# A change to a kernel

A Trainium2 kernel in raw Bass. Each change is traced through the code before it is run; then its result is given, and at the end why.

## The inputs

From the reference program:

~~~python
kernel_name = 'mk_seq_postln_d2_jaxref_r8_61a16f'
~~~

The reference program's inputs, by name, type and shape:

~~~text
L0_attn_hidden_states: float32 [4, 1024, 128]
L0_attn_Wq: float32 [128, 128]
L0_attn_Wk: float32 [128, 128]
L0_attn_Wv: float32 [128, 128]
L0_attn_conv_q: float32 [128, 4]
L0_attn_conv_k: float32 [128, 4]
L0_attn_conv_v: float32 [128, 4]
L0_attn_Wb: float32 [4, 128]
L0_attn_Wmix: float32 [4, 128]
L0_attn_norm_w: float32 [32]
L0_attn_Wo: float32 [128, 128]
L0_ffn_router_w: float32 [8, 128]
L0_ffn_w1: float32 [8, 256, 128]
L0_ffn_w2: float32 [8, 128, 256]
L1_attn_a_param: float32 [128]
L1_attn_w_in: float32 [8, 16, 16]
L1_attn_w_a: float32 [8, 16, 16]
L1_ffn_w1_w: float32 [512, 128]
L1_ffn_w1_s: float32 [512]
L1_ffn_w2_w: float32 [512, 128]
L1_ffn_w2_s: float32 [512]
L1_ffn_h1_w: float32 [512, 512]
L1_ffn_h1_s: float32 [512]
L1_ffn_h2_w: float32 [512, 512]
L1_ffn_h2_s: float32 [512]
L1_ffn_w3_w: float32 [128, 512]
L1_ffn_w3_s: float32 [128]
~~~

## The kernel

This version passes the check below. Parts that the changes do not touch are left out, as marked.

~~~python
from contextlib import ExitStack
import numpy as np
import concourse.bass as bass
import concourse.mybir as mybir
from concourse.alu_op_type import AluOpType as ALU
F32 = mybir.dt.float32
F32R = mybir.dt.float32r
U32 = mybir.dt.uint32
ACT = mybir.ActivationFunctionType
AX = mybir.AxisListType
B, L, D = 4, 1024, 128
NH, DK, C = 4, 32, 32
TOK = 128
NT = L // TOK
W = B * TOK
CN = TOK // C
CT = B * CN
NC = NT * CT
TAPS = 4
HALO = TAPS - 1
E, HID = 8, 256
# ... lines 22 to 24 left out
LN_EPS, RMS_EPS, L2_EPS = 1e-5, 1e-5, 1e-6
WF = 2 * FF + 2 * FC * FF + FC * 128
# ... lines 27 to 34 stand in the diff
C_ID, C_MEAN, C_HEAD, C_CAUSAL, C_EYE, C_SEL = 0, 128, 256, 384, 416, 448
N_CONST = C_SEL + E
V_S1, V_S2, V_HS1, V_HS2, V_S3, V_NORM, V_AP = 0, 4, 8, 12, 16, 17, 18
V_EPS, V_L2E, N_VEC = 19, 20, 21
def build(nc, io):
    ctx = ExitStack()
    with ctx:
# ... lines 42 to 88 left out
        pk = sb("pk", [128, CT, NPACK, C])
# ... lines 90 to 95 left out
        ws = [sb("ws0", [128, PIECE])]
        tb = sb("tb", [128, B, CN, C])
        texp = sb("texp", [128, 2, B, NH, C])
        spread = sb("spread", [128, 8, NH, C])
        sexp = sb("sexp", [128, B, NH, DK])
        qpc = sb("qpc", [128, B, 2, C])
# ... lines 102 to 106 left out
        wmh = sb("wmh", [128, WM], F32R); wml = sb("wml", [128, WM], F32R)
        wfh = sb("wfh", [128, WF], F32R);
        at_wfl = top[0]
        wfl = sb("wfl", [128, WF], F32R)
        assert top[0] <= nc.sbuf_usable_end, top[0]
        wqkv = over("wqkv", [128, 3, 128], F32, temps)
        conv = over("conv", [128, 3, TAPS, 128], F32, temps + 2048)
# ... lines 114 to 120 stand in the diff
        ttps = [over("ttp", [128, 2 * CT, C], F32, at_fa + 12288), over("ttp3", [128, 2 * CT, C], F32, at_xth)]
        ws.append(over("ws1", [128, PIECE], F32, temps + 6144))
# ... lines 123 to 125 left out
        pk1, pk2 = (over(n, [128, CT, NPACK, C], F32, at) for n, at in (("pk1", i1), ("pk2", at_fb)))
# ... lines 127 to 131 left out
        kspread = [[spread[:, :, :, :], texp[:, :, :, :, :].rearrange("p s b h c -> p (s b) h c")],
                   [gb[:, :, :].rearrange("p s (g h c) -> p (s g) h c", h=NH, c=C),
# ... lines 134 to 150 stand in the diff
            beta_proj qkv_proj qkv_act sq_done ss_done rs_ln rs_act kq_done kt_done vt_done kexp_done gram_done
            bt_ready beta_tmp beta_tok_done gram_read
# ... lines 153 to 160 left out
        S = {n: sem(n) for n in names}
# ... lines 162 to 173 left out
        V, A, P, G = nc.vector, nc.scalar, nc.tensor, nc.gpsimd
# ... lines 175 to 184 left out
        LN_EXP = "natural_log_exp_and_others"
# ... lines 186 to 196 left out
        def steps(half):
            return range(0, 16) if half == 0 else range(16, C - 1)
        def pack_slot(t):
            return 0 if t == 0 else 1 if t in (1, 3) else 2
        def schedule(eng, dense, tails):
# ... lines 202 to 208 left out
            with eng.Fori(2, NT - 2) as t:
                tails(t - 1, t, t + 1, t - 2)
                dense(t + 1, t + 2, t - 1)
            tails(NT - 3, NT - 2, NT - 1, NT - 4)
            dense(NT - 1, None, NT - 3)
            tails(NT - 2, NT - 1, None, NT - 3)
            dense(None, None, NT - 2)
            tails(NT - 1, None, None, NT - 2)
            dense(None, None, NT - 1)
            tails(None, None, None, NT - 1)
        @block.sync
        def _(sp):
            def load_x(t):
                sp.dma_start(xt[:, :, :], io["xh"][:, bass.ds(t * B, B), :]).then_inc(S["x_in"], 16)
            def load_tb(t):
                sp.dma_start(tb[:, :, :, :].rearrange("p b n c -> p (b n) c"),
                             io["tt"][:, bass.ds(t * CT, CT), :]).then_inc(S["tb_in"], 16)
            def load_tile(t):
                sp.wait_ge(*after("o_ready", t))
                sp.dma_start(pk[:, :, 1:, :], io["pack"][:, bass.ds(t * CT, CT), :, :]).then_inc(S["pk_loaded"], 16)
                load_tb(t)
                sp.wait_ge(S["wo_done"], t)
                load_x(t)
            def store_out(t):
                sp.wait_ge(*after("x4", t + 1))
                sp.dma_start(io["out"][:, bass.ds(t * W, W)], f1[:, :]).then_inc(S["out_stored"], 16)
            def load_xs(t):
                need(sp, "beta_proj", t)
                need(sp, "xt_ready", t)
                sp.dma_start(xs[:, :, :], io["xh"][:, t * B:(t + 1) * B, :]).then_inc(S["xs_in"], 16)
            def load_piece(p):
# ... lines 240 to 248 stand in the diff
                need(sp, "vt_done", t + 1)
                need(sp, "pk_stored", 16 * (t - 1))
                sp.dma_start(io["pack"][:, t * CT:(t + 1) * CT, :, :], pks[t][:, :, 1:, :]).then_inc(S["pk_stored"], 16)
            def store_tt(p):
                need(sp, "t_ready", p + 1)
                need(sp, "tt_stored", 16 * p)
                sp.dma_start(io["tt"][:, 2 * p * CT:2 * (p + 1) * CT, :], ttps[p // 3][:, :, :]).then_inc(S["tt_stored"], 16)
            sp.dma_start(wqkv[:, :, :], io["wqkv"]).then_inc(S["conv_in"], 16)
            sp.dma_start(conv[:, :, :, :], io["conv"]).then_inc(S["conv_in"], 16)
            load_xs(0)
            sp.dma_start(wsm[:, :, :], io["wsm"]).then_inc(S["w_in"], 16)
            sp.dma_start(vec[:, :], io["vec"]).then_inc(S["w_in"], 16)
            sp.dma_start(cst[:, :], io["cst"]).then_inc(S["cst_in"], 16)
            sp.dma_start(wr[:, :], io["wr"]).then_inc(S["fw_in"], 16)
            sp.dma_start(iota[:, :], io["iota"]).then_inc(S["fw_in"], 16)
            for p in PIECES[0]:
                load_piece(p)
            load_x(0)
            load_xs(1)
            for t in range(LEAD - 1):
                load_xs(t + 2)
                for p in PIECES[t + 1]:
                    load_piece(p)
                if t:
# ... lines 273 to 293 stand in the diff
                        sp.wait_ge(S["pk_stored"], 16 * (a + 1))
                    load_tile(a + 1)
# ... lines 296 to 309 stand in the diff
            sp.wait_ge(*after("out_stored", 16 * NT))
        @block.tensor
        def _(pe):
# ... lines 313 to 320 left out
            def beta(t):
                pe.wait_ge(S["xs_in"], 16 * t + 16)
                if t < LEAD:
                    need(pe, "bt_ready", t)
                    bk = 3
                else:
                    need(pe, "gram_read", 2 * t)
                    if t == NT - 1:
                        pe.wait_ge(*after("gb_ready", E))
                    bk = 7
                mm(by_seq(bank[bk][:, :]), wsm[:, 0, :], xs[:, :, HALO:HALO + TOK]).then_inc(S["beta_proj"], 1)
            def project(t, m):
                pe.wait_ge(S["xt_ready"], t + 1)
                if t < LEAD:
                    need(pe, "qkv_act", 3 * (t - 1) + m + 1)
                elif m < 2:
                    need(pe, "rs_ln", 2 * (t - 1) + m + 1)
                    if t == NT - 1:
                        pe.wait_ge(*after("gelu_done", 3 * E))
                else:
                    need(pe, "gram_read", 2 * (t - 1) + 1)
                    if t == NT - 1:
                        pe.wait_ge(*after("yg_ready", E))
                o = m if t < LEAD else 4 + m
                xh, xl = xsh[x_slot(t)], xsl[x_slot(t)]
                for k in range(TAPS):
                    i = mm3(by_seq(bank[o][:, :]), wtaph[:, m, k, :], wtapl[:, m, k, :],
                            xh[:, :, k:k + TOK], xl[:, :, k:k + TOK], start=k == 0, stop=k == TAPS - 1)
                i.then_inc(S["qkv_proj"], 1)
# ... lines 350 to 366 left out
            beta(0)
            for m in range(3):
                project(0, m)
# ... lines 370 to 372 left out
            for t in range(LEAD):
                squares(t)
                if t + 1 < LEAD:
                    beta(t + 1)
                    for m in range(3):
                        project(t + 1, m)
# ... lines 379 to 384 left out
            def mean_product(n, t, src, bk):
                pe.wait_ge(S["y" + n], t + 1)
                mm(bank[bk][:, :], mean_w, src[:, :]).then_inc(S["mu" + n], 1)
            def var_product(n, t, src, bk):
                pe.wait_ge(S["sq" + n], t + 1)
                mm(bank[bk][:, :], mean_w, src[:, :]).then_inc(S["var" + n], 1)
# ... lines 391 to 418 left out
            def up(t, e):
                pe.wait_ge(*after("x1", t + 1))
                for c in range(HC):
                    pe.wait_ge(*after("gelu_done", 3 * (E * t + e) - 1 + c if e else 3 * E * t))
                    o = O_UP + e * HID + c * 128
                    mm3(bank[4 + c][:, :], wmh[:, o:o + 128], wml[:, o:o + 128], x1h[:, :], x1l[:, :])\
# ... lines 425 to 429 left out
            def down(t, e):
                pe.wait_ge(*after("lo0", E * t + e + 1))
                pe.wait_ge(*after("yg_ready", E * t + e))
                for c in range(HC):
                    if c == 1:
                        pe.wait_ge(*after("lo1", E * t + e + 1))
                    o, s = O_DN + (e * HC + c) * 128, (e % 2) * HC + c
                    i = mm3(bank[6][:, :], wmh[:, o:o + 128], wml[:, o:o + 128], fbh[:, s, :], fbl[:, s, :],
                            start=c == 0, stop=c == HC - 1)
                i.then_inc(S["dn_done"], 1)
            def dense(m, a, f, s1=None, inv=0):
# ... lines 441 to 443 left out
                if isinstance(m, int) and m in (0, 1):
                    pe.wait_ge(S["ws_lo"], WM // PIECE)
                    pe.wait_ge(S["rs_ln"], 2 * (LEAD + 2 + m))
                    pe.wait_ge(S["gram_read"], 2 * (LEAD + 2 + m))
                for e in range(E):
                    if s1 is not None:
                        if e == 0:
                            beta(s1)
                        if e < 3:
                            project(s1, e)
# ... lines 454 to 472 left out
                        delta_wu(a, e // 2 + 1)
                    if f is not None and e == E - 1:
# ... lines 475 to 480 stand in the diff
                for c in range(FC):
                    pe.wait_ge(S["f2_ready"], FC * f + c + 1)
                    w = O_W3 + c * 128
                    i = mm3(bank[6][:, :], wfh[:, w:w + 128], wfl[:, w:w + 128], fah[:, c, :], fal[:, c, :],
                            start=c == 0, stop=c == FC - 1)
                i.then_inc(S["w3_done"], 1)
            def glu(f, c):
# ... lines 488 to 490 left out
                mm3(bank[o][:, :], wfh[:, g:g + 128], wfl[:, g:g + 128], x3h[:, :], x3l[:, :]).then_inc(S["g_done"], 1)
                pe.wait_ge(*after("glu_f", FC * f + max(c - 1, 0)))
                mm3(bank[o + 1][:, :], wfh[:, u:u + 128], wfl[:, u:u + 128], x3h[:, :], x3l[:, :]).then_inc(S["u_done"], 1)
            def hidden(f, o, base, xh, xl, ready, done, chunks=range(FC)):
                for c, p in [(c, p) for c in chunks for p in (o, o + 1)]:
# ... lines 496 to 500 left out
                    i = mm3(bank[4 + p][:, :], wfh[:, w:w + 128], wfl[:, w:w + 128], xh[:, c, :], xl[:, c, :],
                            start=c == 0, stop=c == FC - 1)
                    if c == FC - 1:
# ... lines 504 to 511 stand in the diff
                        pe.wait_ge(S["ws_lo"], NPIECE)
                    pe.wait_ge(*after("x3_ready", f + 1))
# ... lines 514 to 519 left out
                    glu(f, 1)
                if a is not None:
# ... lines 522 to 533 stand in the diff
                    pe.wait_ge(*after("glu_f", FC * f + FC - 1))
                    hidden(f, 0, O_H1, fah, fal, "fa_ready", "h1_done")
                    pe.wait_ge(*after("glu_f", FC * f + FC))
                if a is not None:
# ... lines 538 to 540 left out
                    if isinstance(a, int) and a == 0:
                        pe.wait_ge(S["wo_cen"], 1)
# ... lines 543 to 549 stand in the diff
                    mm(bank[0][:, :], wsm[:, 3, :], x2[:, :]).then_inc(S["lru_proj"], 1)
# ... lines 551 to 556 stand in the diff
                    pe.wait_ge(S["ors_done"], 2 * a + 2)
                    var_product("1", a, a2, 2)
# ... lines 559 to 590 left out
        def _(act):
# ... lines 592 to 594 left out
            A.activation(wtaph[:, :, :, :], wtap[:, :, :, :], ACT.Copy).then_inc(S["wtap_hi"], 1)
            def heads_in(t, m):
                s, p = slot(t), last_in(slot, t)
                act.wait_ge(S["qkv_proj"], 3 * t + m + 1)
                bk = bank[m if t < LEAD else 4 + m]
                if t == NT - 1 and m == 0:
                    act.wait_ge(*after("dn_done", E))
                    act.wait_ge(*after("yg_ready", E))
                if m < 2:
                    need(act, "kq_done", 2 * p + 2)
                    need(act, "gram_done", 2 * p + 2)
                    A.activation(kq[s][m], bk[:, :], ACT.Silu).then_inc(S["qkv_act"], 1)
                    act.wait_ge(S["qkv_act"], 3 * t + m + 1)
                    A.activation(squ[s][m], kq[s][m], ACT.Square).then_inc(S["sq_done"], 1)
                else:
                    need(act, "pk_stored", 16 * last_in(pack_slot, t))
                    A.activation(pks[t][:, :, SV, :], by_chunk(bk[:, :]), ACT.Silu).then_inc(S["qkv_act"], 1)
            def beta_in(t):
                act.wait_ge(S["beta_proj"], t + 1)
                need(act, "beta_tmp", last_in(slot, t) + 1)
                if t == NT - 1:
                    act.wait_ge(*after("d2", 1))
                A.activation(btanh[slot(t)], bank[3 if t < LEAD else 7][:, :], ACT.Tanh, scale=0.5).then_inc(S["bt_ready"], 1)
            def norms(t):
                s = slot(t)
                A.preload_act_table_set(LN_EXP)
                for m in range(2):
                    act.wait_ge(S["ss_done"], 2 * t + m + 1)
                    A.activation(squ[s][m], bank[4 + m][:, :], ACT.Ln, bias=l2e).then_inc(S["rs_ln"], 1)
                for m in range(2):
                    act.wait_ge(S["rs_ln"], 2 * t + m + 1)
                    A.activation(squ[s][m], squ[s][m], ACT.Exp, scale=-0.5).then_inc(S["rs_act"], 1)
            def key_spread(t, g):
# ... lines 628 to 630 left out
                for h in range(NH):
                    i = A.activation(kspread[s][g][:, :, h, :], pks[t][:, g * 8:(g + 1) * 8, SK, :], ACT.Copy,
                                     scale=head_w[:, h * DK:h * DK + 1])
                i.then_inc(S["kexp_done"], 1)
            def high_parts(t):
                for p in PIECES[t]:
                    act.wait_ge(*loaded(p))
                    if p in CENTRED:
                        act.wait_ge(S["ws_cen"], CENTRED.index(p) + 1)
                    A.activation(high_of(p), buf_of(p)[:, :], ACT.Copy).then_inc(S["ws_hi"], 1)
            act.wait_ge(S["w_in"], 32)
            for t in range(LEAD):
                for m in range(3):
                    heads_in(t, m)
                beta_in(t)
                high_parts(t)
                norms(t)
                if t == 0:
                    act.wait_ge(S["sp_step"], 1)
                    A.activation(spv[:, 1:2], spv[:, 0:1], ACT.Exp, scale=-1.0).then_inc(S["sp_step"], 1)
            def square(n, t, src, dst):
                act.wait_ge(*after("d" + n, t + 1))
                A.activation(dst[:, :], src[:, :], ACT.Square).then_inc(S["sq" + n], 1)
            def rstd_ln(n, t, bk, dst):
                act.wait_ge(S["var" + n], t + 1)
                A.activation(dst[:, :], bank[bk][:, :], ACT.Ln, bias=eps).then_inc(S["rs" + n], 1)
            def rstd_exp(n, t, dst):
                act.wait_ge(*after("rs" + n, 2 * t + 1) if n in "34" else (S["rs" + n], 2 * t + 1))
                A.activation(dst[:, :], dst[:, :], ACT.Exp, scale=-0.5).then_inc(S["rs" + n], 1)
            def dense(m, a, f, s1=None, inv=0):
                for e in range(E):
                    if s1 is not None:
                        if e < 3:
                            heads_in(s1, e)
                        if e == 3:
                            beta_in(s1)
                            norms(s1)
# ... lines 668 to 673 stand in the diff
                        act.wait_ge(S["up_done"], HC * k + 1)
                        act.wait_ge(*after("lo0", k))
                        if e == 0 and f is not None:
                            act.wait_ge(S["f2_ready"], FC * f + 3)
                        A.activation(hf[:, 0, :], bank[4][:, :], ACT.Gelu).then_inc(S["gelu_done"], 1)
                        act.wait_ge(*after("dn_done", E * m + max(e - 1, 0)))
                        if e == 0 and isinstance(m, int) and m in (0, 1):
                            act.wait_ge(S["pk_stored"], 16 * (LEAD + 1 + m))
                        A.activation(fbh[:, s, :], bank[4][:, :], ACT.Gelu).then_inc(S["gelu_done"], 1)
# ... lines 683 to 686 left out
                        A.activation(hf[:, 1, :], bank[5][:, :], ACT.Gelu).then_inc(S["gelu_done"], 1)
                        act.wait_ge(S["gbp_done"], k + 1)
                        act.wait_ge(*after("yg_ready", E * m + max(e - 1, 0)))
                        A.activation(gb[:, e % 2, :], bank[7][:, :], ACT.Copy).then_inc(S["gb_ready"], 1)
                    if a is not None and e == 5:
                        act.wait_ge(S["mixl_done"], a + 1)
                        act.wait_ge(*after("x1", a))
                        A.activation(a4[:, :], bank[3][:, :], ACT.Tanh, scale=0.5).then_inc(S["mix_act"], 1)
                    if f is not None and e == 3:
                        square("4", f, f1, f2)
            def silu(f, c):
                act.wait_ge(S["g_done"], FC * f + c + 1)
                act.wait_ge(*after("glu_f", FC * f + max(c - 1, 0)))
                A.activation(gb[:, c % 2, :], bank[4 + 2 * (c % 2)][:, :], ACT.Silu,
                             scale=vec[:, V_S1 + c:V_S1 + c + 1]).then_inc(S["g_act"], 1)
            def gelu(f, o, done, acted, v, free, n):
                act.wait_ge(S[done], FC * f + o + 1 + (1 if done in START else 0))
                act.wait_ge(*after(free, n))
                A.activation(hf[:, o % 2, :], bank[4 + o][:, :], ACT.Gelu, scale=vec[:, v + o:v + o + 1])\
# ... lines 706 to 716 left out
            def tails(f, m, a, l, s1=None, inv=0):
                F_, M_, A_, L_ = f is not None, m is not None, a is not None, l is not None
                if F_:
                    act.wait_ge(*after("yg_ready", E * (f + 2 if M_ else NT)))
                    silu(f, 0)
# ... lines 722 to 729 stand in the diff
                    square("2", m, m1, m2)
# ... lines 731 to 736 stand in the diff
                if L_:
                    rstd_ln("4", l, 3, f3)
                if M_:
                    rstd_ln("2", m, 1, m3)
                if A_:
                    act.wait_ge(S["ors_done"], 2 * a + 1)
                    A.activation(a5[:, :], a5[:, :], ACT.Exp, scale=-0.5).then_inc(S["ors_done"], 1)
                if M_:
                    rstd_exp("2", m, m3)
# ... lines 746 to 754 stand in the diff
                if M_:
                    act.wait_ge(S["x2"], m + 1)
                    act.wait_ge(S["lru_proj"], 2 * m + 1)
# ... lines 758 to 763 stand in the diff
                if A_ or M_:
                    A.preload_act_table_set(LN_EXP)
                if M_:
                    act.wait_ge(S["lru_t"], 2 * m + 2)
                    A.activation(m4[:, :], m2[:, :], ACT.Exp, scale=spv[:, 11:12], bias=spv[:, 11:12])\
                        .then_inc(S["lru_a"], 1)
                    A.activation(m3[:, :], m2[:, :], ACT.Exp, scale=spv[:, 10:11], bias=spv[:, 10:11])\
                        .then_inc(S["lru_a"], 1)
                    act.wait_ge(S["lru_m"], m + 1)
                    A.activation(m4[:, :], m4[:, :], ACT.Ln, scale=-1.0).then_inc(S["lru_l"], 1)
                    act.wait_ge(S["lru_l"], m + 1)
                    A.activation(m4[:, :], m4[:, :], ACT.Exp, scale=0.5).then_inc(S["lru_mult"], 1)
                if A_:
# ... lines 777 to 785 left out
                if M_:
# ... lines 787 to 790 left out
                if A_:
                    act.wait_ge(S["tk3"], a + 1)
                    A.activation(gw[:, :, 0], gw[:, :, 1], ACT.Tanh, scale=0.5).then_inc(S["th_done"], 1)
                if M_:
# ... lines 795 to 801 stand in the diff
                    gelu2(f, 3)
            schedule(act, dense, tails)
        @block.gpsimd
        def _(pool):
# ... lines 806 to 814 left out
            def low_parts(t):
                for p in PIECES[t]:
                    pool.wait_ge(S["ws_hi"], p + 1)
                    G.tensor_tensor(low_of(p), buf_of(p)[:, :], f32(high_of(p)), ALU.subtract).then_inc(S["ws_lo"], 1)
            def solve(p, rows):
                apm, tpm = apms[p // 3], tpms[p // 3]
                for j in rows:
                    n, k, done = C - 1 - j, j + 1, (C - 1) * (p // 2) + j
                    if j == 0:
                        pool.wait_ge(S["inv_in"], p + 1)
                        pool.wait_ge(S["tinit"], 2 * p + 2)
                    need(pool, "tg_step", done)
                    m = tmp[:, 0:n * k].rearrange("p (i k) -> p i k", i=n)
                    a = rep(apm[:, j, j + 1:C].rearrange("p (i o) -> p i o", o=1), 2, k)
                    r = rep(tpm[:, j:j + 1, 0:k], 1, n)
                    G.tensor_tensor(m, a, r, ALU.mult).then_inc(S["tg_mul"], 1)
                    pool.wait_ge(S["tg_mul"], done + 1)
                    o = tpm[:, j + 1:C, 0:k]
                    G.tensor_tensor(o, o, m, ALU.subtract).then_inc(S["tg_step"], 1)
            def solve_init(p):
                tpm = tpms[p // 3]
                need(pool, "t_turned", p)
                if p == 3:
                    pool.wait_ge(S["ws_lo"], NPIECE)
                G.memset(tpm[:, :, :], 0.0).then_inc(S["tinit"], 1)
                pool.wait_ge(S["tinit"], 2 * p + 1)
                G.memset(tpm[:, :, :].rearrange("p i k -> p (i k)")[:, 0:C * C:C + 1], 1.0).then_inc(S["tinit"], 1)
            solve_init(0)
            for t in range(LEAD):
                low_parts(t)
                key_spread(t, 0)
                key_spread(t, 1)
            def t_spread(a, n):
                if isinstance(a, int) and a == 0:
                    pool.wait_ge(S["gram_done"], 2 * LEAD - 2)
                    pool.wait_ge(S["t_ready"], 1)
                    src = ttps[0][:, 0:CT, :].rearrange("p (b n) c -> p b n c", b=B)
                else:
                    pool.wait_ge(S["tb_in"], 16 * a)
                    src = tb
                pool.wait_ge(*after("m2_done", CN * a + max(n - 1, 0)))
                G.tensor_tensor(texp[:, n % 2, :, :, :], rep(src[:, :, n:n + 1, :], 2, NH), heads(B), ALU.mult)\
                    .then_inc(S["texp_ready"], 1)
            def dense(m, a, f, s1=None, inv=0):
                if s1 is not None:
                    t_spread(0, 0)
                    t_spread(0, 1)
# ... lines 862 to 868 stand in the diff
                        s = (e % 2) * HC + 1
                        G.tensor_tensor(fbl[:, s, :], hf[:, 1, :], f32(fbh[:, s, :]), ALU.subtract)\
                            .then_inc(S["lo1"], 1)
                        if e:
# ... lines 873 to 876 left out
                                pool.wait_ge(*after("acc_ready", (E - 1) * m + e - 1))
                            G.tensor_tensor(acc[:, :], (x1 if e == 1 else acc)[:, :], yg[:, (e - 1) % 2, :], ALU.add)\
# ... lines 879 to 891 stand in the diff
                        pool.wait_ge(S["glu_hi"], FC * f + c + 1)
# ... lines 893 to 924 stand in the diff
            tt, ts, stt = V.tensor_tensor, V.tensor_scalar, V.scalar_tensor_tensor
            dve.wait_ge(S["conv_in"], 32)
# ... lines 927 to 937 left out
            def unit_rows(t):
                s = slot(t)
                pack = pks[t]
                need(dve, "pk_stored", 16 * last_in(pack_slot, t))
                for m in range(2):
                    dve.wait_ge(S["rs_act"], 2 * t + m + 1)
                    tt(pack[:, :, SK + m, :], by_chunk(kq[s][m]), by_chunk(squ[s][m]), ALU.mult).then_inc(S["kq_done"], 1)
                dve.wait_ge(S["kq_done"], 2 * t + 1)
                V.transpose(pack[:, :, SKT, :], pack[:, :, SK, :]).then_inc(S["kt_done"], 1)
# ... lines 947 to 950 left out
            def beta_rows(t):
# ... lines 952 to 955 left out
                ts(beta_tok[:, t * CT:(t + 1) * CT], btran[s][:, 0:W:C], 0.5, 0.5, ALU.mult, ALU.add)\
                    .then_inc(S["beta_tok_done"], 1)
            def gram_rows(t, g):
                pack = pks[t]
                bk = bank[6 + g][:, :].rearrange("p (c s i) -> p c s i", c=8, s=2)
                dve.wait_ge(S["gram_done"], 2 * t + g + 1)
                dve.wait_ge(S["beta_tok_done"], t + 1)
                need(dve, "inv_in", t // 2)
                c0 = t % 2 * CT + g * 8
                tt(pack[:, g * 8:(g + 1) * 8, SATT, :], bk[:, :, 1, :],
                   rep(causal.rearrange("p (o i) -> p o i", o=1), 1, 8), ALU.mult)
                tt(kkp[:, c0:c0 + 8, :], bk[:, :, 0, :],
                   rep(beta_tok[:, t * CT + g * 8:t * CT + g * 8 + 8].rearrange("p (c o) -> p c o", o=1), 2, C),
                   ALU.mult).then_inc(S["gram_read"], 1)
            def solve_in(p):
                dve.wait_ge(S["gram_read"], 4 * p + 4)
                need(dve, "t_turned", p)
                V.transpose(apms[p // 3][:, :, :], kkp[:, :, :].rearrange("p c j -> p j c")).then_inc(S["inv_in"], 1)
            def solve(p, rows):
                apm, tpm = apms[0], tpms[0]
                for j in rows:
                    n, k, done = C - 1 - j, j + 1, (C - 1) * (p // 2) + j
                    if j == 0:
                        dve.wait_ge(S["inv_in"], p + 1)
                        dve.wait_ge(S["tinit"], 2 * p + 2)
                    need(dve, "tv_step", done)
                    m = tmp[:, 0:n * k].rearrange("p (i k) -> p i k", i=n)
                    a = rep(apm[:, j, j + 1:C].rearrange("p (i o) -> p i o", o=1), 2, k)
                    r = rep(tpm[:, j:j + 1, 0:k], 1, n)
                    tt(m, a, r, ALU.mult).then_inc(S["tv_mul"], 1)
                    dve.wait_ge(S["tv_mul"], done + 1)
                    o = tpm[:, j + 1:C, 0:k]
                    tt(o, o, m, ALU.subtract).then_inc(S["tv_step"], 1)
            def solve_out(p):
                ttp = ttps[p // 3]
                if p % 2 == 0:
                    dve.wait_ge(S["tv_step"], (C - 1) * (p // 2 + 1))
                else:
                    dve.wait_ge(S["tg_step"], (C - 1) * (p // 2 + 1))
                if p:
                    dve.wait_ge(S["tt_stored"], 16 * p)
                    dve.wait_ge(S["texp_ready"], CN)
                V.transpose(ttp[:, :, :].rearrange("p c i -> p i c"), tpms[p // 3][:, :, :]).then_inc(S["t_turned"], 1)
                dve.wait_ge(S["t_turned"], p + 1)
                tt(ttp[:, :, :], ttp[:, :, :],
                   rep(beta_tok[:, 2 * p * CT:2 * (p + 1) * CT].rearrange("p (c o) -> p c o", o=1), 2, C), ALU.mult)\
                    .then_inc(S["t_ready"], 1)
# ... lines 1003 to 1008 left out
            def centre_pieces(t):
                for p in PIECES[t]:
# ... lines 1011 to 1017 stand in the diff
                        i = CENTRED.index(p)
                        centre_rows(w, wsum[:, 4 * i:4 * i + 4], "ws", i + 1)
# ... lines 1020 to 1054 left out
            centre_rows(wsm[:, 2:3, :], wsum[:, 20:21], "wo", 1)
            for t in range(LEAD):
# ... lines 1057 to 1068 stand in the diff
                beta_rows(t)
                if t == 1:
                    softplus_log()
                if t == 2:
                    solve_in(0)
                    solve(0, range(0, 11))
                if t == 3:
                    solve(0, range(16, 22))
                gram_rows(t, 0)
                gram_rows(t, 1)
# ... lines 1079 to 1112 left out
            def dense(m, a, f, s1=None, inv=0):
                if a is not None:
                    delta_spread(a, 0)
                for e in range(E):
                    if s1 is not None:
                        if e == 4:
# ... lines 1119 to 1130 stand in the diff
                        dve.wait_ge(*after("gelu_done", 3 * k + 2))
                        dve.wait_ge(*after("dn_done", E * m + max(e - 1, 0)))
# ... lines 1133 to 1141 left out
                    if e == 0:
                        x = m - 1 if m is not None else f + 1 if f is not None else NT
                        if not isinstance(x, int) or 0 <= x < NT:
# ... lines 1145 to 1155 left out
                if s1 is not None:
                    gram_rows(s1, 1)
# ... lines 1158 to 1171 left out
                if inv == 3:
                    solve_out(3)
            def tails(f, m, a, l, s1=None, inv=0):
                F_, M_, A_, L_ = f is not None, m is not None, a is not None, l is not None
                def glu(c):
# ... lines 1177 to 1179 left out
                    if c == 0 and isinstance(f, int) and f == 0:
                        dve.wait_ge(S["tt_stored"], 48)
                    if c == 0:
                        dve.wait_ge(*after("lo1", E * (f + 2 if M_ else NT)))
# ... lines 1184 to 1198 left out
                if F_:
                    glu(0)
# ... lines 1201 to 1206 stand in the diff
                        .then_inc(S["og_done"], 1)
                if M_:
                    scale("2", m, m1, m3, x2).then_inc(S["x2"], 1)
                if L_:
# ... lines 1211 to 1213 left out
                if M_:
# ... lines 1215 to 1233 left out
                if A_:
# ... lines 1235 to 1241 left out
                if s1 is not None:
                    unit_rows(s1)
                    if s1 + 1 < NT:
                        split_x(s1 + 1)
                if M_:
                    centre("3", m, m1, 0)
                hi1(3)
                if A_:
# ... lines 1250 to 1266 left out
                        i = tt(gt2[:, :, s, :], rep(iota[:, :].rearrange("p (o e) -> p o e", o=1), 1, B),
                               rep(mf[:, :, s:s + 1], 2, E), ALU.is_equal)
# ... lines 1269 to 1279 stand in the diff
                    dve.wait_ge(S["tk6"], 2 * a + 1)
                    ts(gw[:, :, 0], gw[:, :, 0], 0.5, 0.5, ALU.mult, ALU.add).then_inc(S["tk6"], 1)
# ... lines 1282 to 1286 left out
                    dve.wait_ge(S["tk7"], a + 1)
                    tt(gate[:, :, :], gt2[:, :, 0, :], gt2[:, :, 1, :], ALU.add).then_inc(S["gate_ready"], 1)
# ... lines 1289 to 1308 stand in the diff
    T = lambda m: np.ascontiguousarray(m.T)
    x = f("L0_attn_hidden_states")
    xp = np.pad(x, ((0, 0), (HALO, 0), (0, 0)))
    xh = np.stack([xp[b, t * TOK:t * TOK + TOK + HALO].T for t in range(NT) for b in range(B)], axis=1)
# ... lines 1313 to 1347 left out
    ins = dict(xh=xh, wqkv=wqkv, conv=conv, wsm=wsm, cst=cst, vec=vec, wr=f("L0_ffn_router_w").T, wm=np.concatenate([w1, w2], axis=1),
               wf=np.concatenate([m.reshape(128, -1) for m in (
# ... lines 1350 to 1352 left out
def program(nc, ins):
    io = {n: nc.dram_tensor(f"in_{n}", v.shape, F32, kind="ExternalInput").ap() for n, v in ins.items()}
    io["out"] = nc.dram_tensor("out_0", (128, NT * W), F32, kind="ExternalOutput").ap()
    io["pack"] = nc.dram_tensor("pack", (128, NC, NPACK - 1, C), F32, kind="Internal").ap()
    io["tt"] = nc.dram_tensor("tt", (128, NC, C), F32, kind="Internal").ap()
    build(nc, io)
def kernel(**inputs):
# ... lines 1360 to 1366 left out
    return out.reshape(128, NT, B, TOK).transpose(2, 1, 3, 0).reshape(B, L, D)
~~~

## The check

Each version is built for the chip and then run in the instruction-level simulator with its race detector on. The run must end, and the outputs must be finite and agree with the reference within bounds. A version can fail by a data race, a semaphore race, a deadlock, NaN or inf, wrong values, a read of memory that it has not written, or a refusal by the build. The simulator fills memory that was never written with NaN and refuses most reads of bytes that still belong to an earlier tile.

## Change 1, to the kernel above

~~~diff
--- before.py
+++ after.py
@@ -27,8 +27,8 @@
 WM = 2 * E * HID
 PIECE = 512
 NPIECE = (WM + WF) // PIECE
-PIECES = ((0, 1), (2, 3), (4, 5), (6, 7), (8, 9), (10, 11, 12), (13, 14, 15), (16, 17, 18))
-PIECE_BUF = tuple(p % 2 if p < 16 else 0 for p in range(NPIECE))
+PIECES = ((0, 1), (2, 3), (4, 5, 6), (7, 8, 9), (10, 11, 12), (13, 14), (15, 16), (17, 18))
+PIECE_BUF = tuple(p % 2 for p in range(NPIECE))
 LEAD = 5
 SK, SQ, SV, SATT, SKT, SVT = range(6)
 NPACK = 6
@@ -114,7 +114,7 @@
         wtap = over("wtap", [128, 3, TAPS, 128], F32, at_x)
         wtaph = over("wtaph", [128, 3, TAPS, 128], F32R, at_f)
         wtapl = over("wtapl", [128, 3, TAPS, 128], F32R, at_x3)
-        i1 = at_wfl + 4 * 2560
+        i1 = at_wfl
         kkp = over("kkp", [128, 2 * CT, C], F32, at_fa)
         apms = [over("apm", [128, C, C], F32, at_fa + 4096), over("apm3", [128, C, C], F32, at_xth)]
         tpms = [over("tpm", [128, C, C], F32, at_fa + 8192), over("tpm3", [128, C, C], F32, at_xs)]
@@ -134,17 +134,23 @@
                     over("spread1", [128, 8, NH, C], F32, at_fb + 12288)[:, :, :, :]]]
         O_G, O_U, O_H1, O_H2, O_W3 = 0, FF, 2 * FF, 2 * FF + FC * FF, 2 * FF + 2 * FC * FF
         O_UP, O_DN = 0, E * HID
-        def col_of(p):
+        NM = WM // PIECE
+        def up_or_down(p):
             return (O_DN + p * PIECE) % WM
+        def dense_part(p):
+            return O_W3 if p == NM else 3072 + (p - NM - 1) * PIECE if p < NM + 5 else (p - NM - 5) * PIECE
         def buf_of(p):
             return ws[PIECE_BUF[p]]
         def loaded(p):
             return S[f"ws_in{PIECE_BUF[p]}"], 16 * (PIECE_BUF[:p].count(PIECE_BUF[p]) + 1)
-        CENTRED = tuple(p for p in range(NPIECE) if p * PIECE < WM - O_DN or p * PIECE >= WM + O_W3)
+        CENTRED = tuple(range((WM - O_DN) // PIECE)) + (NM,)
+        def part_of(p, moe, ff):
+            o = up_or_down(p) if p < NM else dense_part(p)
+            return (moe if p < NM else ff)[:, o:o + PIECE]
         def high_of(p):
-            return wmh[:, col_of(p):col_of(p) + PIECE] if p * PIECE < WM else wfh[:, p * PIECE - WM:(p + 1) * PIECE - WM]
+            return part_of(p, wmh, wfh)
         def low_of(p):
-            return wml[:, col_of(p):col_of(p) + PIECE] if p * PIECE < WM else wfl[:, p * PIECE - WM:(p + 1) * PIECE - WM]
+            return part_of(p, wml, wfl)
         names = """w_in cst_in conv_in x_in pk_stored pk_loaded tb_in fw_in ws_in0 ws_in1 ws_hi ws_lo xs_in tt_stored
             ws_sum ws_mean ws_cen s3_row s3_read cen_ready w3_scaled wo_sum wo_mean wo_cen
             wtap_f wtap_hi wtap_done xt_hi xt_ready
@@ -240,9 +246,7 @@
                 need(sp, "ws_lo", max([q + 1 for q in range(p) if PIECE_BUF[q] == PIECE_BUF[p]], default=0))
                 if p == 1:
                     sp.wait_ge(S["wtap_f"], 1)
-                src = io["wm"][:, col_of(p):col_of(p) + PIECE] if p * PIECE < WM else \
-                    io["wf"][:, p * PIECE - WM:(p + 1) * PIECE - WM]
-                sp.dma_start(buf_of(p)[:, :], src).then_inc(S[f"ws_in{PIECE_BUF[p]}"], 16)
+                sp.dma_start(buf_of(p)[:, :], part_of(p, io["wm"], io["wf"])).then_inc(S[f"ws_in{PIECE_BUF[p]}"], 16)
             def store_pack(t):
                 need(sp, "gram_read", 2 * t + 2)
                 need(sp, "kt_done", t + 1)
@@ -273,21 +277,22 @@
                     store_pack(t)
             store_tt(0)
             store_pack(LEAD - 1)
-            load_piece(10)
-            load_piece(11)
             def dense(m, a, f, s1=None, inv=0):
                 if s1 is not None:
                     load_xs(s1 + 1)
-                    load_piece(12)
+                    for p in PIECES[s1]:
+                        load_piece(p)
                     store_pack(s1)
-                    load_piece(13)
-                    load_piece(14)
+                if inv == 1:
+                    store_tt(2)
                 if inv == 3:
                     store_tt(3)
                     sp.wait_ge(S["tt_stored"], 64)
             def tails(f, m, a, l, s1=None, inv=0):
                 if s1 is not None and s1 + 1 < NT:
                     load_xs(s1 + 1)
+                    for p in PIECES[s1]:
+                        load_piece(p)
                 if a is not None and (not isinstance(a, int) or a < NT - 1):
                     if isinstance(a, int) and a in (0, 1):
                         sp.wait_ge(S["tt_stored"], 16 * (a + 1))
@@ -296,14 +301,10 @@
                 if s1 is not None:
                     if s1 + 1 < NT:
                         store_tt(1)
-                        load_piece(15)
-                        load_piece(16)
-                    else:
-                        load_piece(17)
-                        load_piece(18)
                     store_pack(s1)
-                    if s1 + 1 == NT:
-                        store_tt(2)
+                    if s1 + 1 < NT:
+                        for p in PIECES[s1 + 1]:
+                            load_piece(p)
                 if l is not None:
                     store_out(l)
             schedule(sp, dense, tails)
@@ -475,6 +476,9 @@
                         if a is not None:
                             pe.wait_ge(*after("mix_act", a + 1))
                         var_product("4", f, f2, 3)
+                if s1 is not None:
+                    beta(s1 + 1)
+                    project(s1 + 1, 0)
                 if m is not None:
                     down(m, E - 1)
             def output_product(f):
@@ -504,8 +508,9 @@
                         i.then_inc(S[done], 1)
             def tails(f, m, a, l, s1=None, inv=0):
                 if s1 is not None:
-                    beta(s1)
-                    project(s1, 0)
+                    if s1 + 1 == NT:
+                        beta(s1)
+                        project(s1, 0)
                 if f is not None:
                     last = f + 2 if m is not None else NT
                     if isinstance(f, int) and f == 0:
@@ -522,12 +527,12 @@
                     pe.wait_ge(S["osq_done"], a + 1)
                     pe.wait_ge(*after("o_copied", CN * a + CN))
                     mm(bank[2][:, :], head_w, a2[:, :]).then_inc(S["oss_done"], 1)
-                if s1 is not None:
-                    project(s1, 1)
                 if f is not None:
                     glu(f, 2)
                 if m is not None:
                     var_product("2", m, m2, 1)
+                if s1 is not None:
+                    project(s1, 1)
                 if f is not None:
                     glu(f, 3)
                     pe.wait_ge(*after("g_act", FC * f + FC - 1))
@@ -543,7 +548,7 @@
                         pe.wait_ge(S["cen_ready"], 1)
                     mm(by_seq(bank[3][:, :]), centre_w[:, :], xv, stop=False)
                     mm(bank[3][:, :], wsm[:, 2, :], a3[:, :], start=False).then_inc(S["wo_done"], 1)
-                if s1 is not None:
+                if s1 is not None and m is None:
                     project(s1, 2)
                 if m is not None:
                     pe.wait_ge(S["x2"], m + 1)
@@ -551,6 +556,8 @@
                     mm(bank[1][:, :], wsm[:, 4, :], x2[:, :]).then_inc(S["lru_proj"], 1)
                 if f is not None:
                     hidden(f, 2, O_H1, fah, fal, "fa_ready", "h1_done")
+                if s1 is not None and m is not None:
+                    project(s1, 2)
                 if s1 is not None:
                     squares(s1)
                 if a is not None:
@@ -668,6 +675,8 @@
                             key_spread(s1, 0)
                             key_spread(s1, 1)
                             high_parts(s1)
+                    if isinstance(m, int) and m == 0 and e == 2:
+                        high_parts(NT - 1)
                     if m is not None:
                         k = E * m + e
                         s = (e % 2) * HC
@@ -722,8 +731,6 @@
                 if A_:
                     act.wait_ge(*after("o_ready", a + 1))
                     A.activation(a2[:, :], a1[:, :], ACT.Square).then_inc(S["osq_done"], 1)
-                if s1 is not None:
-                    heads_in(s1, 0)
                 if F_:
                     silu(f, 1)
                 if M_:
@@ -731,6 +738,8 @@
                 if F_:
                     silu(f, 2)
                     silu(f, 3)
+                if A_ or M_ or L_:
+                    A.preload_act_table_set(LN_EXP)
                 if A_:
                     act.wait_ge(S["oss_done"], a + 1)
                     A.activation(a5[:, :], bank[2][:, :], ACT.Ln, scale=1.0 / DK, bias=eps).then_inc(S["ors_done"], 1)
@@ -746,9 +755,11 @@
                 if L_:
                     rstd_exp("4", l, f3)
                 if s1 is not None:
+                    heads_in(s1, 0)
                     heads_in(s1, 1)
-                    heads_in(s1, 2)
-                    beta_in(s1)
+                    if not M_:
+                        heads_in(s1, 2)
+                        beta_in(s1)
                 if F_:
                     gelu1(f, 0)
                     gelu1(f, 1)
@@ -758,6 +769,9 @@
                     A.activation(m1[:, :], bank[0][:, :], ACT.Tanh, scale=0.5).then_inc(S["lru_t"], 1)
                     act.wait_ge(S["lru_proj"], 2 * m + 2)
                     A.activation(m2[:, :], bank[1][:, :], ACT.Tanh, scale=0.5).then_inc(S["lru_t"], 1)
+                if s1 is not None and M_:
+                    heads_in(s1, 2)
+                    beta_in(s1)
                 if A_:
                     act.wait_ge(S["wo_done"], a + 1)
                     A.activation(a2[:, :], bank[3][:, :], ACT.Square).then_inc(S["sq1"], 1)
@@ -795,7 +809,7 @@
                     A.preload_act_table_set(LN_EXP)
                     rstd_ln("3", m, 1, m3)
                     rstd_exp("3", m, m3)
-                if s1 is not None:
+                if s1 is not None and not M_:
                     high_parts(s1)
                 if F_:
                     gelu2(f, 2)
@@ -862,7 +876,7 @@
                     solve_init(1)
                 for e in range(E):
                     if s1 is not None:
-                        solve(1, range(3 * e, 3 * e + 3))
+                        solve(1, range(4 * e, min(4 * e + 4, C - 1)))
                     if m is not None:
                         k = E * m + e
                         pool.wait_ge(S["hi1"], k + 1)
@@ -879,13 +893,15 @@
                                 .then_inc(S["acc_ready"], 1)
                     if a is not None and e in (1, 3):
                         t_spread(a, e // 2 + 2)
-                    if inv == 1:
-                        solve(3, range(e, e + 1))
+                    if inv == 1 and e == E - 1:
+                        solve_init(3)
                     if inv == 3:
-                        solve(3, range(20 + e, min(21 + e, C - 1) if e < 7 else C - 1))
+                        solve(3, range(16 + 2 * e, min(18 + 2 * e, C - 1)))
                     if s1 is not None:
-                        if e == 3:
+                        if e == 7:
                             low_parts(s1)
+                    if isinstance(m, int) and m == 0 and e == 2:
+                        low_parts(NT - 1)
             def tails(f, m, a, l, s1=None, inv=0):
                 if f is not None:
                     for c in range(FC):
@@ -893,32 +909,26 @@
                         G.tensor_tensor(fal[:, c, :], hf[:, c % 2, :], f32(fah[:, c, :]), ALU.subtract)\
                             .then_inc(S["fa_ready"], 1)
                         if inv == 2:
-                            solve(3, range(8 + c, 9 + c))
+                            solve(3, range(c, c + 1))
                     for o in range(FC):
                         pool.wait_ge(S["h1_hi"], FC * f + o + 1)
                         G.tensor_tensor(fbl[:, o, :], hf[:, o % 2, :], f32(fbh[:, o, :]), ALU.subtract)\
                             .then_inc(S["fb_ready"], 1)
                         if inv == 2:
-                            solve(3, range(12 + o, 13 + o))
-                if s1 is not None:
-                    if s1 + 1 < NT:
-                        solve(1, range(24, C - 1))
+                            solve(3, range(4 + o, 5 + o))
                 if a is not None and (not isinstance(a, int) or a < NT - 1):
                     t_spread(a + 1, 0)
                     t_spread(a + 1, 1)
-                if s1 is not None:
+                if s1 is not None and s1 + 1 < NT:
                     low_parts(s1)
-                    if s1 + 1 < NT:
-                        solve_init(2)
-                    else:
-                        solve_init(3)
+                    solve_init(2)
                 if f is not None:
                     for o in range(FC):
                         pool.wait_ge(S["h2_hi"], FC * f + o + 1)
                         G.tensor_tensor(fal[:, o, :], hf[:, o % 2, :], f32(fah[:, o, :]), ALU.subtract)\
                             .then_inc(S["f2_ready"], 1)
                         if inv == 2:
-                            solve(3, range(16 + o, 17 + o))
+                            solve(3, range(8 + 2 * o, 10 + 2 * o))
             schedule(pool, dense, tails)
         @block.vector
         def _(dve):
@@ -1011,7 +1021,7 @@
                     if p in CENTRED:
                         w = buf_of(p)[:, :].rearrange("p (g o) -> p g o", o=D)
                         dve.wait_ge(*loaded(p))
-                        if p == NPIECE - 1:
+                        if p == NM:
                             tt(w, w, rep(s3row[:, :].rearrange("p (g o) -> p g o", g=1), 1, FC), ALU.mult)\
                                 .then_inc(S["w3_scaled"], 1)
                             dve.wait_ge(S["w3_scaled"], 1)
@@ -1057,12 +1067,12 @@
                 centre_pieces(t)
                 if t == 3:
                     solve(0, range(11, 16))
+                unit_rows(t)
                 if t == 4:
                     solve(0, range(22, C - 1))
-                unit_rows(t)
+                    solve_out(0)
                 value_rows(t)
                 if t == 4:
-                    solve_out(0)
                     solve_in(1)
                 if t + 2 <= LEAD:
                     split_x(t + 2)
@@ -1119,12 +1129,14 @@
                             unit_rows(s1)
                             value_rows(s1)
                             beta_rows(s1)
-                            centre_pieces(s1)
                             split_x(s1 + 1)
                         if e == 6:
                             gram_rows(s1, 0)
                     if isinstance(m, int) and m == 0:
                         solve(2, range(8 + 2 * e, 10 + 2 * e))
+                    if inv == 1 and e == 2:
+                        solve_out(2)
+                        solve_in(3)
                     if m is not None:
                         k = E * m + e
                         s = (e % 2) * HC
@@ -1201,6 +1213,9 @@
                     glu(1)
                     glu(2)
                     glu(3)
+                if s1 is not None and s1 + 1 < NT:
+                    solve_out(1)
+                    solve_in(2)
                 if A_:
                     dve.wait_ge(S["ors_done"], 2 * a + 2)
                     stt(a3[:, :], a1[:, :], vec[:, V_NORM:V_NORM + 1], a5[:, :], ALU.mult, ALU.mult)\
@@ -1269,11 +1284,6 @@
                     i.then_inc(S["tk5"], 1)
                 hi2(0)
                 hi2(1)
-                if s1 is not None:
-                    if s1 + 1 < NT:
-                        solve_out(1)
-                        solve_in(2)
-                    gram_rows(s1, 0)
                 if A_:
                     dve.wait_ge(S["th_done"], a + 1)
                     ts(gw[:, :, 1], gw[:, :, 0], -0.5, 0.5, ALU.mult, ALU.add).then_inc(S["tk6"], 1)
@@ -1289,20 +1299,18 @@
                 hi2(2)
                 hi2(3)
                 if s1 is not None:
-                    gram_rows(s1, 1)
-                    centre_pieces(s1)
+                    gram_rows(s1, 0)
                 if A_:
                     dve.wait_ge(S["gtp_done"], a + 1)
                     V.tensor_copy(gtT[0:E, :], bank[3][0:E, :]).then_inc(S["gt_hi"], 1)
                     dve.wait_ge(S["gt_hi"], a + 1)
                     tt(gtT[32:32 + E, :], bank[3][0:E, :], f32(gtT[0:E, :]), ALU.subtract).then_inc(S["gt_ready"], 1)
                 if s1 is not None:
+                    gram_rows(s1, 1)
                     if s1 + 1 < NT:
                         solve(2, range(8))
                     else:
                         solve(2, range(24, C - 1))
-                        solve_out(2)
-                        solve_in(3)
             schedule(dve, dense, tails)
 def _layout(a):
     f = lambda n: np.asarray(a[n], dtype=np.float32)
~~~

### Trace

1. Hunks in order.
- Constants: `PIECES` regrouped into (4,5,6), (7,8,9), (10,11,12), (13,14), (15,16), (17,18); `PIECE_BUF` is p % 2 throughout.
- `i1` moves from at_wfl+10240 to at_wfl (pk1).
- `dense_part`, `part_of`, `CENTRED`: order of the wf pieces; `high_of`, `low_of` and the load follow.
- SP: piece loads and `store_tt(2)` move.
- PE: beta/project of s1+1 at the end of `dense`; projects 1 and 2 shift in `tails`.
- ACT: `heads_in`, `beta_in`, `high_parts` shift; one more `preload_act_table_set`.
- Pool: the spans of `solve(1)` and `solve(3)`, `solve_init(3)`, `low_parts` move.
- DVE: `NPIECE - 1` becomes `NM`; `solve_out`, `solve_in`, `gram_rows`, `centre_pieces` move.

2. Phase order. Lines 202 to 208 are left out. The printed pattern (`tails(t - 1, t, t + 1, t - 2)` then `dense(t + 1, t + 2, t - 1)`) and the guards fit: dense(a=0, s1=5), tails(a=0, s1=6), dense(0,1), tails(m=0, a=1, s1=7), dense(1,2, inv 1), tails(0,1,2, inv 2), dense(2,3,0, inv 3). This is read from the guards.

3. Piece map. WM = 4096 and NM = 8. With the old 19 pieces, WF = 5632, FF = 512, FC = 4, O_W3 = 5120. p=8 goes to 5120; p=9..12 to 3072, 3584, 4096, 4608; p=13..18 to 0..2560. All eleven blocks are covered once. CENTRED is (0,1,2,3,8), five entries as before, so `wsum` columns 16..19 serve piece 8 and column 20 stays with wo.

4. Does pk1 meet a low part? pk1 is 16*6*32*4 = 12288 bytes, which is wfl columns 0..3071, exactly pieces 13..18. Pieces 8..12 land above it. Piece 13's low write is in dense s1=5. Pack 3 is the last user of pk1. `store_pack(4)` carries `need(sp, "pk_stored", 16 * (t - 1))` = 48; since load_tile(1) waits 16 for tile 1, counting starts at pack 1, so 48 means packs 1 to 3 have landed. SP issues piece 13 only after that, ACT waits `loaded(13)`, Pool waits `ws_hi`. store_pack(3) itself followed gram_read 8, kt_done 4, vt_done 4. The chain closes it.

5. Do three pieces in one lead step deadlock? t=1 on SP: piece 6 (buffer 0) needs ws_lo 5, which is Pool's low of piece 4 at its t=2, after ACT's high of 4. ACT heads_in(2) needs xs 2, issued at SP t=0. SP then issues store_pack(1). At t=2, piece 9 needs ws_lo 8, the low of 7; ACT's heads_in(3,2) waits pk_stored 16, already issued. At t=3, piece 12 needs ws_lo 11; heads_in(4,2) waits pk_stored 32, whose store precedes. No store issued behind a blocked load is needed by that load.

6. Later loads. Dense s1=5: 13 needs ws_lo 12, 14 needs 13, both from Pool's lead step 4. Tails s1=6: 15 needs 14, 16 needs 15, from Pool e==7. The end of that tails: 17 needs 16, 18 needs 17, from `low_parts(6)`, which waits for ACT's `high_parts(6)` under `not M_`; m is None there. ACT and Pool take 17 and 18 at m==0, e==2. One DMA per buffer is in flight, so `loaded` counts hold.

7. Does ws1 at temps+6144 collide when 17 uses it? The tiles at temps are in lines left out. a4 is written in dense s1=5 at e==5, the phase in which the passing version already loads piece 13 into ws1 with no wait between the two, so a4 is not there. If the m tiles lie there, the write follows Pool's low part through acc_ready, d2 and the later products. The printed lines show no collision.

8. Piece 8 reads `s3row` in lead step 3 rather than tails 7. Its writer and waits are in lines left out (names `s3_row`, `s3_read`). `high_parts(3)` waits ws_cen 5, and DVE's `centre_pieces(3)` precedes `unit_rows(3)`, so ACT's norms(3) is not needed first. No printed line breaks it, and no printed line shows the writer.

9. beta(6) and project(6,0) at the end of dense s1=5. xs 6: load_xs(6) heads that SP phase, needing beta_proj 6 and xt_ready 6. beta waits `gram_read` 12, given by DVE's `gram_rows(s1, 1)` just after its e loop; it is the last reader of bank 7. project(6,0) waits xt_ready 7 (split_x(6) at e==4) and rs_ln 11, norms(5)'s read of bank 4. m is None, so `up` does not use bank 4. Tails skips both for s1=6 and issues both for 7, so beta_proj and qkv_proj keep their order.

10. Tails s1=7 on PE and ACT. PE: project 0, var "2", project 1, wo, lru_proj, project 2, squares. ACT: square "2", rstd of "2", heads 0 and 1, lru tanh, heads 2, beta_in. project 1 does not precede var "2" on PE, and lru_proj precedes project 2 as ACT's tanh precedes heads 2. No cycle. For s1=6, projects 1 and 2 and the heads go in the same order, and `og_done` depends on ACT work placed before the heads.

11. Solves. p=1: 4e..4e+3 over e=0..7 gives 0..30, all 31. DVE `solve_out(1)` waits tg_step 31, tt_stored 16 and texp_ready 4, none dependent on that tails. `solve_in(2)` then copies kkp before gram_rows(6), which needs inv_in 3. `solve_init(2)` needs t_turned 2; DVE's solve(2) comes last.
p=2: 0..7, 8..23, 24..30, then solve_out(2) at inv 1, e==2.
p=3: 0..3, 4..7, 8..15, 16..30, all 31.

12. Does kkp survive until dense inv 1? It lies at at_fa; fa is first written by glu of f=0 in the following tails, on DVE after `solve_in(3)`. tpm3 over xs: `solve_init(3)` waits t_turned 3 and ws_lo 19, and solve_out(2) follows gram_rows(7), hence beta(7) and the last split. apm3 over xth: gram_read 16 follows project(7). Shared `tmp`: p=3 waits inv_in 4, after DVE's last p=2 step; p=2 starts after tg_step 31.

13. Stores. `store_tt(2)` at inv 1 waits t_ready 3 from DVE e==2; glu of f=0 waits tt_stored 48, issued one phase before. Tile 4 is loaded after the wait for 64 in dense inv 3. load_tile(2) waits 32, given by store_tt(1).

14. Moved `gram_rows` on DVE. (6,0) and (6,1) now straddle the gate copy that waits gtp_done. The gate transposes use bank 3 while gram uses 6 and 7, and f is None. dense(0) waits gram_read 14, dense(1) 16; both are incremented before the trailing solves. The PE placing of gram is left out.

15. Weighing. No fault is found in the printed lines. The riskiest new access is Pool's low write of pieces 13 and 14 over pk1, closed by `need(sp, "pk_stored", 16 * (t - 1))` in store_pack(4) ahead of piece 13's load. What remains is the unseen writer of `s3row` and the tiles under ws1, a possible race. The forecast is a pass.

Verdict before the run: it passes the check (chance of passing: 77 in 100).

### Result

The version passed the check.

## Why change 1 passed

A near version deadlocked:

~~~text
DeadlockException: Deadlock detected!
simulate(): machine quiescent with 13 timeline(s) still parked — deadlock:
  Core 0: DVE waits for an instruction of its own.
  The program has branches, so an instruction said to be still to come may never run.
  Core 0: DVE is stuck at I-5998 (TensorTensor, kernel.py:974): inv_in (Sem145) is 2 and must be >= 3. DVE I-6017 (StreamTranspose, kernel.py:982) would add 1, but comes 11 instructions after this wait, on the same engine; 1 more instruction would add to it.
[cut]
~~~

From that version to this one (the hunks that bear on the fault; 8 others are left out):

~~~diff
--- before.py
+++ after.py
@@ -1213,4 +1214,7 @@
                     glu(2)
                     glu(3)
+                if s1 is not None and s1 + 1 < NT:
+                    solve_out(1)
+                    solve_in(2)
                 if A_:
                     dve.wait_ge(S["ors_done"], 2 * a + 2)
@@ -1305,6 +1309,4 @@
                     gram_rows(s1, 1)
                     if s1 + 1 < NT:
-                        solve_out(1)
-                        solve_in(2)
                         solve(2, range(8))
                     else:
~~~

The version holds because, in the tails with s1=6, DVE runs `solve_out(1)` and `solve_in(2)` right after the glu calls, ahead of both `gram_rows(s1, ...)` calls.

The rule comes from the code. `gram_rows` carries `need(dve, "inv_in", t // 2)`, which for t=6 asks for 3. Each `solve_in` adds one. `solve_in(0)` and `solve_in(1)` in the lead steps give 2, so the third increment must come from `solve_in(2)`, on the same in-order engine.

The near version put that pair after `gram_rows(s1, 1)`. Its message matches: DVE stuck at I-5998 (TensorTensor), `inv_in` 2 and must be >= 3, with I-6017 (StreamTranspose, the one in `solve_in`) 11 instructions later on DVE. The removed and added `solve_out(1)` / `solve_in(2)` lines are exactly that difference. The base kernel was protected because the pair stood just before `gram_rows(s1, 0)`.

The early pair can be met: `solve_in(2)` waits gram_read 12, reached by `gram_rows(5, 1)` in the preceding dense. The `inv_in` wait in `gram_rows` also protects data: tile 6 writes kkp from c0=0 again, so tiles 4 and 5 must be turned first.

The trace in hindsight. The forecast was right. Step 11 decided it: "`solve_in(2)` then copies kkp before gram_rows(6), which needs inv_in 3" is the order that the near version broke. Step 15 ranked the pk1 overlay as riskiest instead; that chain recounts correctly (12288 bytes, 3072 columns, pk_stored 48).

Step 2 rested on the left-out schedule lines, step 7 on the unseen tiles at temps, step 8 on the unseen writer of `s3row`, and step 14 left the placing of gram on PE unseen. The pass settles the doubts of steps 7 and 8 for the simulator, race detector on; a chip run is not run.

To carry over. When solve or copy-out calls are moved along one engine's stream, count each semaphore that a later call on that same engine waits for, and check that the call giving the last increment is issued before the wait.
